# A change to a kernel

A Trainium2 kernel in raw Bass. Each change is traced through the code before it is run; then its result is given, and at the end why.

## The inputs

From the reference program:

~~~python
kernel_name = 'mk_lm_tower_d1_tok_ids1024_r4_e821d6'
~~~

The reference program's inputs, by name, type and shape:

~~~text
x: int32 [8, 512]
L0_tok_codebook: float32 [2048, 256]
L0_tok_W1: float32 [256, 1024]
L0_tok_b1: float32 [1024]
L0_tok_W2: float32 [1024, 256]
L0_tok_b2: float32 [256]
L0_attn_Wq: float32 [128, 1024]
L0_attn_Wk: float32 [128, 256]
L0_attn_Wv: float32 [128, 256]
L0_attn_Wo: float32 [1024, 256]
L0_attn_q_phase_angle: float32 [16]
L0_attn_alibi_log_slopes: float32 [16]
L0_ffn_U1: float32 [256, 64]
L0_ffn_V1: float32 [64, 1024]
L0_ffn_b1: float32 [1024]
L0_ffn_U2: float32 [1024, 64]
L0_ffn_V2: float32 [64, 256]
L0_ffn_b2: float32 [256]
~~~

## The kernel

This version passes the check below. Parts that the changes do not touch are left out, as marked.

~~~python
import concourse.bass as bass
from concourse import mybir
from contextlib import ExitStack
F32 = mybir.dt.float32
F32R = mybir.dt.float32r
I32 = mybir.dt.int32
U32 = mybir.dt.uint32
ALU = mybir.AluOpType
ACT = mybir.ActivationFunctionType
P = 128
ROWS, DIM, HID = 2048, 256, 1024
B, T = 8, 512
NT = T // P
HEADS, D, KVH = 16, 64, 4
REP = HEADS // KVH
PAIRS = HEADS // 2
RANK, FF = 64, 1024
KD = DIM // P
KH = HID // P
# ... lines 20 to 32 left out
def lm_tower(nc, x, codebook, W1, b1, W2, b2, Wq, Wk, Wv, Wo, angle, log_slope, U1, V1, c1, U2, V2, c2, out):
    table = nc.dram_tensor("token_table", (ROWS, ROW), F32, kind="Internal").ap()
    early_rows = nc.dram_tensor("early_rows", (ROWS, DIM + P), F32, kind="Internal").ap()
    early_values = nc.dram_tensor("early_values", (ROWS, KVH * D), F32, kind="Internal").ap()
    with ExitStack() as ctx:
        def sem(name):
            return ctx.enter_context(nc.semaphore(name))
        def sb(name, shape, dt=F32):
            return ctx.enter_context(nc.sbuf_tensor(name, shape, dt))
        ident = sb("ident", [P, P])
        causal = sb("causal", [P, TRI])
        slope = sb("slope", [P, HEADS])
        idx = sb("idx", [P, B, NT], I32)
        wq_hi, wq_lo = sb("wq_hi", [P, HEADS * D], F32R), sb("wq_lo", [P, HEADS * D], F32R)
        wk_hi, wk_lo = sb("wk_hi", [P, KVH, 2, D], F32R), sb("wk_lo", [P, KVH, 2, D], F32R)
        wo_hi, wo_lo = sb("wo_hi", [P, PAIRS, DIM], F32R), sb("wo_lo", [P, PAIRS, DIM], F32R)
        u1_hi, u1_lo = sb("u1_hi", [P, KD, 2, RANK], F32R), sb("u1_lo", [P, KD, 2, RANK], F32R)
        v1_hi, v1_lo = sb("v1_hi", [P, FF], F32R), sb("v1_lo", [P, FF], F32R)
        u2 = sb("u2", [P, KF, RANK])
        v2_hi, v2_lo = sb("v2_hi", [P, DIM], F32R), sb("v2_lo", [P, DIM], F32R)
        c1_col = sb("c1_col", [P, KF])
        c2_row = sb("c2_row", [P, DIM])
        y_hi, y_lo = sb("y_hi", [P, KD, T], F32R), sb("y_lo", [P, KD, T], F32R)
        xn = sb("xn", [P, NT, DIM])
        left_in, right_in, values_in = sem("left_in"), sem("right_in"), sem("values_in")
        tok_hi, tok_lo = y_hi[:, 0, :], y_lo[:, 0, :]
        wv_hi, wv_lo = y_hi[:, 1, 0:KVH * D], y_lo[:, 1, 0:KVH * D]
        scratch = sb("scratch", [P, T])
        tokens = [scratch[:, t * P:(t + 1) * P] for t in range(NT)]
        vals = xn
        ps = ctx.enter_context(nc.psum_tensor("ps", [P, 8 * 512], F32))
        def bank(n):
            return ps[:, n * 512:(n + 1) * 512]
        with ExitStack() as part:
            token_table(nc, part, locals())
        with ExitStack() as part:
            layer(nc, part, locals())
def token_table(nc, part, env):
    g = env
    bank, ident, causal, slope = g["bank"], g["ident"], g["causal"], g["slope"]
    def sem(name):
        return part.enter_context(nc.semaphore(name))
    def sb(name, shape, dt=F32):
        return part.enter_context(nc.sbuf_tensor(name, shape, dt))
    CH = 512
    NC = ROWS // CH
    STEPS = NC * KH
    BEHIND, HID_RING = 2, 4
    w1_f, w2_f = sb("w1_f", [P, KD, HID]), sb("w2_f", [P, KH, DIM])
    w1_hi, w1_lo = sb("w1_hi", [P, KD, HID], F32R), sb("w1_lo", [P, KD, HID], F32R)
    w2_hi, w2_lo = sb("w2_hi", [P, KH, DIM], F32R), sb("w2_lo", [P, KH, DIM], F32R)
    b1_col, b2_row = sb("b1_col", [P, KH]), sb("b2_row", [P, DIM])
    wq_f, rot, rot2 = sb("wq_f", [P, HEADS * D]), sb("rot", [P, HEADS * D]), sb("rot2", [P, HEADS * D])
    wk_f, wv_f, wo_f = sb("wk_f", [P, KVH * D]), sb("wv_f", [P, KVH * D]), sb("wo_f", [P, PAIRS, DIM])
    u1_f, v1_f, v2_f = sb("u1_f", [P, KD, RANK]), sb("v1_f", [P, FF]), sb("v2_f", [P, DIM])
    ang, turns_i, turns = sb("ang", [P, HEADS]), sb("turns_i", [P, HEADS], I32), sb("turns", [P, HEADS])
    sin_t, half, cos_t, inv = sb("sin_t", [P, HEADS]), sb("half", [P, HEADS]), sb("cos_t", [P, HEADS]), sb("inv", [P, HEADS])
    ls = sb("ls", [P, HEADS])
    key_i = g["scratch"][:, :].bitcast(I32)
    rows = sb("rows", [P, 2, NT, DIM])
    ct_hi, ct_lo = sb("ct_hi", [P, 2, KD, CH], F32R), sb("ct_lo", [P, 2, KD, CH], F32R)
    hid = sb("hid", [P, 2, CH])
    hid_hi, hid_lo = sb("hid_hi", [P, HID_RING, CH], F32R), sb("hid_lo", [P, HID_RING, CH], F32R)
    made = sb("made", [P, NT, DIM + P])
    row_stats, row_mv = sb("row_stats", [P, NT, 6]), sb("row_mv", [P, NT, 2])
    var, guess, tmp, power = (sb("row_var", [P, NT]), sb("row_guess", [P, NT]), sb("row_tmp", [P, NT]),
# ... lines 99 to 105 stand in the diff
                                                sem("wv_low"))
    ident_done, pool_step, v_step, trig_in, trig_out = (sem("ident_done"), sem("pool_step"), sem("v_step"),
                                                        sem("trig_in"), sem("trig_out"))
    rest_high = sem("rest_high")
    ct_full, ct_high, ct_low = sem("ct_full"), sem("ct_high"), sem("ct_low")
    hid_full, hid_made, hid_high, hid_low, hid_used = (sem("hid_full"), sem("hid_made"), sem("hid_high"), sem("hid_low"),
                                                       sem("hid_used"))
    row_half, row_kept = sem("row_half"), sem("row_kept")
    half_set, var_done, guess_done = sem("half_set"), sem("var_done"), sem("guess_done")
    pos_normed, tok_normed = sem("pos_normed"), sem("tok_normed")
    tok_full, tok_high, tok_low, v_full, v_kept = (sem("tok_full"), sem("tok_high"), sem("tok_low"), sem("v_full"),
                                                   sem("v_kept"))
    def hid_bank(n):
        return bank(n % 2)
    def ct_bank(k):
        return bank(2 + k)
    def row_bank(t):
# ... lines 123 to 128 stand in the diff
              8: (g["u1_hi"][:, :, :, :], g["u1_lo"][:, :, :, :], twice(flat(u1_f), KD)),
              9: (g["v1_hi"][:, :], g["v1_lo"][:, :], v1_f[:, :]),
# ... lines 131 to 137 stand in the diff
            def load_rows(i):
                if i >= 2:
                    sp.wait_ge(ct_full, KD * (i - 1))
# ... lines 141 to 149 stand in the diff
                sp.dma_start(w2_f[:, 2 * k:2 * k + 2, :], g["W2"][2 * k * P:(2 * k + 2) * P, :]
                             .rearrange("(k p) n -> p k n", p=P)).then_inc(w2_in[k], 16)
            sp.dma_start(b2_row[:, :], g["b2"].partition_broadcast(P)).then_inc(b_in, 16)
            for i in range(1, NC):
# ... lines 154 to 168 stand in the diff
            def step(ins):
                steps[0] += 1
                ins.then_inc(pool_step, 1)
                pool.wait_ge(pool_step, steps[0])
            step(pool.memset(ident[:, :], 0.0))
            pool.affine_select(out=ident[:, :], in_=ident[:, :], compare_op=ALU.not_equal, fill=1.0, base=0,
                               pattern=[[-1, P]], channel_multiplier=1).then_inc(ident_done, 1)
            pool.dma_start(ang[:, :], g["angle"].partition_broadcast(P)).then_inc(ang_in, 16)
            pool.dma_start(ls[:, :], g["log_slope"].partition_broadcast(P)).then_inc(ang_in, 16)
            step(pool.iota(key_i, pattern=[[1, T]], base=0, channel_multiplier=0))
            for q in range(NT):
                n = P * (q + 1)
                step(pool.tensor_copy(causal[:, Q_AT[q]:Q_AT[q] + n], key_i[:, 0:n]))
                step(pool.affine_select(out=causal[:, Q_AT[q]:Q_AT[q] + n], in_=causal[:, Q_AT[q]:Q_AT[q] + n],
# ... lines 183 to 189 stand in the diff
            pool.dma_start(u1_f[:, :, :], g["U1"].rearrange("(k p) n -> p k n", p=P)).then_inc(rest_in, 16)
            pool.dma_start(v1_f[0:RANK, :], g["V1"]).then_inc(rest_in, 16)
            pool.dma_start(v1_f[RANK:P, :], g["V1"]).then_inc(rest_in, 16)
            pool.dma_start(g["u2"][:, :, :], g["U2"].rearrange("(k p) n -> p k n", p=P)).then_inc(rest_in, 16)
# ... lines 194 to 201 left out
            for i in range(NC):
# ... lines 203 to 205 left out
        def _(act):
            def ct_highs(i):
                for k in range(KD):
                    act.wait_ge(ct_full, KD * i + k + 1)
                    if i >= 2:
                        act.wait_ge(hid_full, KH * (i - 1))
                    act.activation(ct_hi[:, i % 2, k, :], ct_bank(k), ACT.Copy).then_inc(ct_high, 1)
            def tok_highs(i):
# ... lines 214 to 216 left out
                act.activation(tok_hi, ct_bank(0), ACT.Copy).then_inc(tok_high, 1)
            def keep_values(i):
                if i >= 1:
                    act.wait_ge(g["values_in"], 16 * i)
                    act.wait_ge(g["right_in"], 16 * i)
                for n in range(2):
                    act.wait_ge(v_full, 2 * i + n + 1)
# ... lines 224 to 238 stand in the diff
                if n == 0:
                    act.wait_ge(b_in, 32)
                act.wait_ge(hid_full, n + 1)
                if n >= 2:
# ... lines 243 to 248 left out
                act.activation(hid_hi[:, n % HID_RING, :], hid[:, n % 2, :], ACT.Copy).then_inc(hid_high, 1)
                if m == 3 and i + 1 < NC:
                    ct_highs(i + 1)
                if i >= 1 and m == TURN_AT:
                    tok_highs(i - 1)
                if i >= 1 and m == VALUES_AT:
                    keep_values(i - 1)
                if n in halves:
                    hi, _, full = halves[n]
                    act.wait_ge(rest_in, 16 * 11)
                    act.activation(hi, full, ACT.Copy).then_inc(rest_high, 1)
        @block.vector
        def _(dve):
# ... lines 262 to 266 left out
            def ct_lows(i):
                for k in range(KD):
                    dve.wait_ge(ct_high, KD * i + k + 1)
                    dve.tensor_tensor(ct_lo[:, i % 2, k, :], ct_bank(k), ct_hi[:, i % 2, k, :].bitcast(F32), ALU.subtract)\
                        .then_inc(ct_low, 1)
# ... lines 272 to 278 stand in the diff
                    else:
                        dve.wait_ge(hid_used, KH * (i + 1))
                    both = g["ps"][:, (4 + 2 * n) * 512:(6 + 2 * n) * 512].rearrange("p (t c) -> p t c", t=2)[:, :, 0:DIM]
                    dve.tensor_tensor(made[:, 2 * n:2 * n + 2, 0:DIM], both,
                                      b2_row[:, :].unsqueeze(1).broadcast_to([P, 2, DIM]), ALU.add).then_inc(row_kept, 1)
            def norm_front(i):
                dve.wait_ge(row_kept, 2 * i + 2)
                if i >= 1:
                    dve.wait_ge(guess_done, i)
                for t in range(NT):
                    ins = dve.bn_stats(row_stats[:, t, :], made[:, t, 0:DIM])
# ... lines 290 to 294 left out
            def norm_back(i):
# ... lines 296 to 300 left out
                for t in range(NT):
                    ins = dve.tensor_scalar(made[:, t, DIM:DIM + P], made[:, t, P:DIM], row_mv[:, t, 0:1],
                                            guess[:, t:t + 1], ALU.subtract, ALU.mult)
# ... lines 304 to 306 left out
                for t in range(NT):
                    ins = dve.tensor_scalar(tokens[t], made[:, t, 0:P], row_mv[:, t, 0:1],
                                            guess[:, t:t + 1], ALU.subtract, ALU.mult)
                ins.then_inc(tok_normed, 1)
            def tok_lows(i):
                dve.wait_ge(tok_high, i + 1)
                dve.tensor_tensor(tok_lo, ct_bank(0), tok_hi.bitcast(F32), ALU.subtract).then_inc(tok_low, 1)
# ... lines 314 to 329 stand in the diff
                    at = slice(2 * n, 2 * n + 2)
                    dve.wait_ge(w2_high, n + 1)
                    dve.tensor_tensor(w2_lo[:, at, :], w2_f[:, at, :], w2_hi[:, at, :].bitcast(F32), ALU.subtract)\
                        .then_inc(w2_low, 1)
# ... lines 334 to 336 left out
                dve.tensor_tensor(hid_lo[:, n % HID_RING, :], hid[:, n % 2, :], hid_hi[:, n % HID_RING, :].bitcast(F32),
                                  ALU.subtract).then_inc(hid_low, 1)
# ... lines 339 to 342 left out
                if m == 3 and i + 1 < NC:
# ... lines 344 to 346 left out
                if i >= 1 and m == TURN_AT:
                    tok_lows(i - 1)
                if n in halves:
                    hi, lo, full = halves[n]
                    dve.wait_ge(rest_high, n - 5)
                    low = dve.tensor_tensor(lo, full, hi.bitcast(F32), ALU.subtract)
                    if n == 6:
                        low.then_inc(wv_low, 1)
                if n == 13:
                    dve.wait_ge(trig_out, 3)
                    step(dve.tensor_tensor(cos_t[:, :], half[:, :], half[:, :], ALU.mult))
                    step(dve.tensor_scalar(cos_t[:, :], cos_t[:, :], -2.0, 1.0, ALU.mult, ALU.add))
                    step(dve.tensor_scalar(slope[:, :], slope[:, :], LEAST_SLOPE, None, ALU.max))
                    step(dve.reciprocal(inv[:, :], slope[:, :]))
# ... lines 361 to 373 left out
                if n == 24:
                    step(dve.tensor_tensor(pairs(rot, 0), pairs(rot, 0), pairs(rot2, 0), ALU.subtract))
# ... lines 376 to 379 left out
                if n == 31:
                    dve.tensor_tensor(g["wq_lo"][:, :], rot[:, :], g["wq_hi"][:, :].bitcast(F32), ALU.subtract)
            keep_rows(NC - 1)
            norm_front(NC - 1)
            norm_back(NC - 1)
        @block.tensor
        def _(pe):
            def turn_rows(i):
                pe.wait_ge(rows_in[i % 2], 16 * (i // 2 + 1))
                if i >= 1:
                    pe.wait_ge(ct_low, KD * i)
                if i >= 3:
                    pe.wait_ge(v_kept, 2 * (i - 2))
                for k in range(KD):
                    for t in range(NT):
                        mm = pe.transpose(ct_bank(k)[:, t * P:(t + 1) * P], rows[:, i % 2, t, k * P:(k + 1) * P], ident[:, :])
                    mm.then_inc(ct_full, 1)
            def first_product(n):
                i, m = divmod(n, KH)
                if m == 0:
                    pe.wait_ge(ct_low, KD * (i + 1))
                if n >= 2:
# ... lines 402 to 409 stand in the diff
                mm.then_inc(hid_full, 1)
            def second_product(n):
                i, m = divmod(n, KH)
                pe.wait_ge(hid_low, n + 1)
                if i == 0:
                    pe.wait_ge(w2_low, m // 2 + 1)
                for t in range(NT):
                    if m == 0 and i >= 1:
                        pe.wait_ge(row_kept, 2 * (i - 1) + t // 2 + 1)
                    at = slice(t * P, (t + 1) * P)
# ... lines 420 to 422 left out
                    mm = pe.matmul(row_bank(t), lo, w2_hi[:, m, :], start=False, stop=m == KH - 1, skip_group_check=True)
                    if m == KH - 1 and t == 1:
                        mm.then_inc(row_half, 1)
                mm.then_inc(hid_used, 1)
            def turn_tokens(i):
                pe.wait_ge(tok_normed, i + 1)
                pe.wait_ge(ct_low, KD * min(i + 3, NC))
                for t in range(NT):
                    mm = pe.transpose(ct_bank(0)[:, t * P:(t + 1) * P], tokens[t], ident[:, :])
                mm.then_inc(tok_full, 1)
            def make_values(i):
                pe.wait_ge(tok_low, i + 1)
                pe.wait_ge(wv_low, 1)
                for t in range(NT):
                    dst = ct_bank(1 - t // 2)[:, t % 2 * DIM:(t % 2 + 1) * DIM]
                    at = slice(t * P, (t + 1) * P)
# ... lines 439 to 445 left out
            for n in range(STEPS + BEHIND):
                if n < STEPS:
                    first_product(n)
                if n % KH == 3 and n // KH + 1 < NC:
                    turn_rows(n // KH + 1)
                if n >= BEHIND:
                    second_product(n - BEHIND)
                if KH <= n < STEPS and n % KH == TURN_AT:
                    turn_tokens(n // KH - 1)
                if KH <= n < STEPS and n % KH == VALUES_AT:
                    make_values(n // KH - 1)
ALL = B * HEADS
SLOTS = ALL + HEADS
O_RING = 10
# ... lines 460 to 472 stand in the diff
        out.append(("y", i - 1, 0))
# ... lines 474 to 480 stand in the diff
            out.append(("w", b, j - 1 - LAG))
        if s == ALL + 1 + LAG:
            out += [("w", b, 0), ("w", b, 1)]
        if j == 8 + LAG:
            out.append(("y", b, 1))
        if j == 9 + LAG:
            out.append(("u", b, 0))
        if j == 10 + LAG:
# ... lines 489 to 492 left out
        if j == 13 + LAG:
            out += [("d", b, 0), ("d", b, 1)]
    return out
def burst(s):
    return ("f", s // HEADS - 1, 0) in second(s)
def two_banks():
    out = []
    for s in range(SLOTS):
        out += [("s", s, j) for j in range(len(UNITS))] * (s < ALL)
        out += [use for use in second(s) if use[0] == "f" and use[2] % 4 < 2]
        out += [("W", B - 1, m) for m in range(2)] * (s == ALL - 1)
# ... lines 504 to 506 left out
def layer(nc, part, env):
    g = env
    ident, causal, slope, bank, idx = g["ident"], g["causal"], g["slope"], g["bank"], g["idx"]
    def sem(name):
        return part.enter_context(nc.semaphore(name))
    def sb(name, shape, dt=F32):
        return part.enter_context(nc.sbuf_tensor(name, shape, dt))
    token_rows = sb("token_rows", [P, 3, NT, ROW])
    h, pos, v_rows = token_rows[:, :, :, 0:DIM], token_rows[:, :, :, DIM:DIM + P], token_rows[:, :, :, DIM + P:ROW]
# ... lines 516 to 523 left out
    q_both = sb("q_both", [P, 4, T], F32R)
    probs = sb("probs", [P, P_RING, TRI])
    least, sums = sb("least", [P, P_RING, NT]), sb("sums", [P, P_RING, NT])
    recip = sums
    turned_sb = sb("turned_sb", [P, 2, TRI])
    o_hi, o_lo = sb("o_hi", [P, O_RING, T], F32R), sb("o_lo", [P, O_RING, T], F32R)
    rank_both = sb("rank_both", [P, T], F32R)
    spare = sb("spare", [P, 1])
    ff = sb("ff", [P, FF_RING, T])
    z_hi, z_lo = y_hi[:, 0, :], y_lo[:, 0, :]
    turn_ps = g["ps"][:, 2 * 512:2 * 512 + TRI]
    o_bank, a_bank, c_bank = bank(5), bank(6), bank(7)
    y_bank = (c_bank, a_bank)
    start, rows_in, stored = sem("start"), sem("rows_in"), sem("stored")
    first_values_in = sem("first_values_in")
    tok_full, tok_high, tok_low, last_full, last_kept = (sem("last_tok_full"), sem("last_tok_high"), sem("last_tok_low"),
                                                         sem("last_full"), sem("last_kept"))
    v_step = sem("v_step")
    var_done, guess_done, xn_done, c2_added = sem("var_done"), sem("guess_done"), sem("xn_done"), sem("c2_added")
    x_full, x_high, x_low = sem("x_full"), sem("x_high"), sem("x_low")
    y_full, y_high, y_low = sem("y_full"), sem("y_high"), sem("y_low")
    q_full, q_high, q_low = sem("q_full"), sem("q_high"), sem("q_low")
    k_full, k_high, k_low = sem("k_full"), sem("k_high"), sem("k_low")
    scored, biased, exped, recip_done, normed = (sem("scored"), sem("biased"), sem("exped"), sem("recip_done"),
                                                 sem("normed"))
    turned, moved, valued = sem("turned"), sem("moved"), sem("valued")
    o_high, o_low = sem("o_high"), sem("o_low")
    w_full, h_added = sem("w_full"), sem("h_added")
    u_full, u_high, u_low = sem("u_full"), sem("u_high"), sem("u_low")
    ff_full, ff_made, ff_used = sem("ff_full"), sem("ff_made"), sem("ff_used")
    z_high, z_low = sem("z_high"), sem("z_low")
    d_full, d_added = sem("d_full"), sem("d_added")
    opening = [("x", 0, 0), ("k", 0, 0), ("q", 0, 0)]
    home = {("x", 0, 0): c_bank, ("q", 0, 0): bank(4)}
    every = [("k", 0, 0)] + [use for s in range(SLOTS) for use in first(s) + second(s)]
    def a_of(*use):
        return home.get(use, a_bank)
    before = {}
    for shared in (lambda kind, m: kind in "qkx" or (kind, m) in (("y", 1), ("f", 2), ("f", 6), ("d", 1)),
                   lambda kind, m: kind == "u" or (kind, m) in (("y", 0), ("g", 0), ("d", 0))):
        uses = [use for use in every if shared(use[0], use[2]) or (use[0] == "w" and use[1] < B - 1 and shared("u", 0))]
        before.update(zip(uses[1:], uses))
    emptied = {"q": lambda p, m: (q_low, 2 * p + 2), "k": lambda c, m: (k_low, c + 1),
               "x": lambda b, m: (x_low, b + 1),
               "w": lambda b, t: (h_added, NT * b + t + 1),
               "y": lambda b, k: (y_low, KD * b + k + 1), "u": lambda b, m: (u_low, b + 1),
# ... lines 570 to 581 left out
    with nc.Block() as block:
        @block.sync
        def _(sp):
            sp.wait_ge(last_kept, 2)
# ... lines 586 to 589 left out
            for b in range(B - 1):
                sp.wait_ge(d_added, 2 * b + 2)
                sp.dma_start(g["out"][b:b + 1, :, :].rearrange("a (t p) n -> p (a t) n", p=P), h[:, b % 3, :, :])\
                    .then_inc(stored, 16)
            for n in range(2):
                sp.wait_ge(d_added, 2 * (B - 1) + n + 1)
                sp.dma_start(g["out"][B - 1:B, 2 * n * P:(2 * n + 2) * P, :].rearrange("a (t p) n -> p (a t) n", p=P),
                             h[:, (B - 1) % 3, 2 * n:2 * n + 2, :]).then_inc(stored, 16)
            sp.wait_ge(stored, 16 * (B + 1))
        @block.gpsimd
        def _(pool):
            def gather(b):
                if b >= 3:
                    pool.wait_ge(stored, 16 * (b - 2))
                if b == 1:
                    pool.wait_ge(g["left_in"], 16 * ROWS // T)
                    pool.wait_ge(g["right_in"], 16 * ROWS // T)
                for t in range(NT):
                    pool.indirect_dma_start(out=token_rows[:, b % 3, t, :], out_offset=None, in_=g["table"],
                                            in_offset=bass.IndirectOffsetOnAxis(ap=idx[:, b, t:t + 1].bitcast(U32), axis=0),
                                            bounds_check=ROWS - 1).then_inc(rows_in, 16)
# ... lines 611 to 618 left out
                ins.then_inc(normed, 1)
            def gather_first(columns, src, signal):
                for t in range(NT):
                    pool.indirect_dma_start(out=token_rows[:, 0, t, columns], out_offset=None, in_=src,
                                            in_offset=bass.IndirectOffsetOnAxis(ap=idx[:, 0, t:t + 1].bitcast(U32), axis=0),
                                            bounds_check=ROWS - 1).then_inc(signal, 16)
            pool.memset(minus_half[:, :], -0.5).then_inc(start, 1)
# ... lines 626 to 637 stand in the diff
                if i >= 1 and j == 8 + LAG:
                    b = i - 1
                    pool.wait_ge(xn_done, norm_no["y", b])
                    pool.tensor_tensor(h[:, b % 3, :, :], h[:, b % 3, :, :],
                                       g["c2_row"][:, :].unsqueeze(1).broadcast_to([P, NT, DIM]), ALU.add)\
                        .then_inc(c2_added, 1)
        @block.scalar
        def _(act):
            def exps(s, m):
# ... lines 647 to 649 left out
                act.activation(at, at, ACT.Exp, bias=least[:, s % P_RING, q:q + 1], scale=-1.0,
                               accum_out=sums[:, s % P_RING, q:q + 1]).then_inc(exped, 1)
            def move(s):
# ... lines 653 to 655 left out
                act.activation(turned_sb[:, s % 2, :], turn_ps, ACT.Copy).then_inc(moved, 1)
            def high(kind, n, m):
                if kind == "q":
                    act.wait_ge(q_full, n + 1)
                    for e in range(2):
# ... lines 661 to 663 left out
                        at = slice(e * D, (e + 1) * D)
                        act.activation(q_both[at, s % 4, :], a_of("q", n, 0)[at, :], ACT.Copy).then_inc(q_high, 1)
                if kind == "k":
# ... lines 667 to 669 left out
                    act.activation(k_hi[:, n % 2, :], a_bank, ACT.Copy).then_inc(k_high, 1)
                if kind == "x":
                    act.wait_ge(x_full, n + 1)
                    act.activation(pos_hi[:, n % 2, :], a_of("x", n, m), ACT.Copy).then_inc(x_high, 1)
                if kind == "y":
                    act.wait_ge(y_full, KD * n + m + 1)
                    if m == 0 and n >= 1:
                        act.wait_ge(d_full, 2 * n)
                    act.activation(y_hi[:, m, :], y_bank[m], ACT.Copy).then_inc(y_high, 1)
                if kind == "u":
                    act.wait_ge(u_full, n + 1)
                    act.activation(rank_both[:, :], c_bank, ACT.Copy).then_inc(u_high, 1)
# ... lines 682 to 688 left out
                if kind == "g" and m == KF - 1:
                    act.wait_ge(ff_used, KF * (n + 1))
                    act.activation(z_hi, c_bank, ACT.Copy).then_inc(z_high, 1)
            def o_part(p):
                act.wait_ge(valued, 2 * p + 2)
# ... lines 694 to 699 stand in the diff
                act.wait_ge(last_full, n + 1)
                act.activation(vals[:, 2 * n:2 * n + 2, :], value_bank(n).rearrange("p (t c) -> p t c", t=2), ACT.Copy)\
                    .then_inc(last_kept, 1)
            for use in opening:
                high(*use)
            for s in range(SLOTS):
                if 1 + LAG <= s < ALL + 1 + LAG and not burst(s - 1):
                    move(s - 1 - LAG)
                for use in first(s):
# ... lines 709 to 712 left out
                if (s - LAG) % 2 == 0 and 2 + LAG <= s <= ALL + LAG:
                    o_part((s - 2 - LAG) // 2)
                if s < ALL:
                    exps(s, NT - 1)
                for use in second(s):
                    high(*use)
                    if use[0] == "f" and use[2] == 5 and s < ALL + LAG:
                        move(s - LAG)
                    if use[0] == "f" and use[2] == KF - 1 and s < ALL:
                        act.activation(spare[:, :], ident[:, 0:1], ACT.Exp)
        @block.vector
        def _(dve):
# ... lines 725 to 742 left out
            def norm_back(name):
# ... lines 744 to 753 left out
                if name[1] >= 1:
                    dve.wait_ge(y_full, KD * name[1])
# ... lines 756 to 775 left out
            def low(kind, n, m):
                if kind == "q":
                    for e in range(2):
                        s = 2 * n + e
                        at, to = slice(e * D, (e + 1) * D), slice((1 - e) * D, (2 - e) * D)
                        dve.wait_ge(q_high, s + 1)
                        dve.tensor_tensor(q_both[to, s % 4, :], a_of("q", n, 0)[at, :], q_both[at, s % 4, :].bitcast(F32),
                                          ALU.subtract).then_inc(q_low, 1)
                if kind == "k":
                    dve.wait_ge(k_high, n + 1)
                    dve.tensor_tensor(k_lo[:, n % 2, :], a_bank, k_hi[:, n % 2, :].bitcast(F32), ALU.subtract)\
                        .then_inc(k_low, 1)
                if kind == "x":
                    dve.wait_ge(x_high, n + 1)
                    dve.tensor_tensor(pos_lo[:, n % 2, :], a_of("x", n, m), pos_hi[:, n % 2, :].bitcast(F32), ALU.subtract)\
                        .then_inc(x_low, 1)
                if kind == "w" and n == B - 1:
                    dve.wait_ge(w_full, NT * n + 2 * m + 2)
                    two = h[:, n % 3, 2 * m:2 * m + 2, :]
                    dve.tensor_tensor(two, last_w(m).rearrange("p (t n) -> p t n", t=2), two, ALU.add).then_inc(h_added, 2)
                elif kind == "w":
                    dve.wait_ge(w_full, NT * n + m + 1)
                    dve.tensor_tensor(h[:, n % 3, m, :], c_bank[:, 0:DIM], h[:, n % 3, m, :], ALU.add).then_inc(h_added, 1)
                if kind == "y":
                    dve.wait_ge(y_high, KD * n + m + 1)
                    dve.tensor_tensor(y_lo[:, m, :], y_bank[m], y_hi[:, m, :].bitcast(F32), ALU.subtract).then_inc(y_low, 1)
                if kind == "u":
                    dve.wait_ge(u_high, n + 1)
                    dve.tensor_tensor(rank_both[D:P, :], c_bank[D:P, :], rank_both[D:P, :].bitcast(F32), ALU.subtract)\
                        .then_inc(u_low, 1)
                if kind == "g" and m == KF - 1:
                    dve.wait_ge(z_high, n + 1)
                    dve.tensor_tensor(z_lo, c_bank, z_hi.bitcast(F32), ALU.subtract).then_inc(z_low, 1)
                if kind == "d":
                    dve.wait_ge(c2_added, n + 1)
                    dve.wait_ge(d_full, 2 * n + m + 1)
                    two = h[:, n % 3, 2 * m:2 * m + 2, :]
                    dve.tensor_tensor(two, d_bank[m].rearrange("p (t n) -> p t n", t=2), two, ALU.add).then_inc(d_added, 1)
            def o_rest(p):
                dve.wait_ge(o_high, p + 1)
                dve.tensor_tensor(o_lo[:, p % O_RING, :], o_bank, o_hi[:, p % O_RING, :].bitcast(F32), ALU.subtract)\
                    .then_inc(o_low, 1)
            dve.wait_ge(start, 1)
            dve.wait_ge(tok_high, 1)
            dve.tensor_tensor(tok_lo, bank(2), tok_hi.bitcast(F32), ALU.subtract).then_inc(tok_low, 1)
            for use in opening:
                low(*use)
            for s in range(SLOTS):
                i, j = divmod(s, HEADS)
                if 1 <= s <= ALL:
                    invert(s - 1)
                if s < ALL:
# ... lines 828 to 833 stand in the diff
                for use in second(s - 1):
                    if use[0] == "y":
                        low(*use)
                if s < ALL:
                    least_of(s, 3)
                if (s - LAG) % 2 == 0 and 2 + LAG <= s <= ALL + LAG:
                    o_rest((s - 2 - LAG) // 2)
                for use in first(s):
                    if use[0] == "y":
                        low(*use)
                for use in second(s - 1):
# ... lines 845 to 851 stand in the diff
                if i >= 1 and j == 7 + LAG:
                    norm_back(("y", i - 1))
        @block.tensor
        def _(pe):
# ... lines 856 to 876 left out
            def turn_rows(dst, src):
                for t in range(NT):
                    mm = pe.transpose(dst[:, t * P:(t + 1) * P], src[:, t, :], ident[:, :])
                return mm
            def last_products(t, pairs):
                tok = slice(t * P, (t + 1) * P)
                dst = last_w(t // 2)[:, (t % 2) * DIM:(t % 2 + 1) * DIM]
                for e in pairs:
                    slot = (PAIRS * (B - 1) + e) % O_RING
# ... lines 886 to 888 left out
                    mm = pe.matmul(dst, o_hi[:, slot, tok], g["wo_lo"][:, e, :], start=False, stop=e == PAIRS - 1,
                                   skip_group_check=True)
                return mm
            def last_ahead(t):
                if t % 2 == 0:
                    ring_opened(("W", B - 1, t // 2))
                pe.wait_ge(o_low, PAIRS * B - 2)
                last_products(t, range(PAIRS - 2))
            def product(kind, n, m):
# ... lines 898 to 904 stand in the diff
                    opened((kind, n, m))
                if kind == "q":
                    cols = slice(2 * n % HEADS * D, (2 * n % HEADS + 2) * D)
                    b = n // PAIRS
                    pe.wait_ge(x_low, b + 1)
                    three(a_of("q", n, 0), [((g["wq_hi"][:, cols], g["wq_lo"][:, cols]), (pos_hi[:, b % 2, :], pos_lo[:, b % 2, :]))])\
                        .then_inc(q_full, 1)
                if kind == "k":
                    b, c = divmod(n, KVH)
                    pe.wait_ge(x_low, b + 1)
                    three(a_bank, [((both(g["wk_hi"], c), both(g["wk_lo"], c)), (pos_hi[:, b % 2, :], pos_lo[:, b % 2, :]))])\
                        .then_inc(k_full, 1)
                if kind == "x":
                    pe.wait_ge(rows_in, 16 * NT * (n + 1))
                    turn_rows(a_of("x", n, m), pos[:, n % 3, :, :]).then_inc(x_full, 1)
                if kind == "w" and n == B - 1:
                    pe.wait_ge(o_low, PAIRS * (n + 1))
                    last_products(2 * m, range(PAIRS - 2, PAIRS))
                    last_products(2 * m + 1, range(PAIRS - 2, PAIRS)).then_inc(w_full, 2)
                elif kind == "w":
                    pe.wait_ge(o_low, PAIRS * (n + 1))
                    tok = slice(m * P, (m + 1) * P)
                    three(c_bank[:, 0:DIM],
                          [((o_hi[:, (PAIRS * n + e) % O_RING, tok], o_lo[:, (PAIRS * n + e) % O_RING, tok]),
                            (g["wo_hi"][:, e, :], g["wo_lo"][:, e, :])) for e in range(PAIRS)]).then_inc(w_full, 1)
# ... lines 930 to 932 left out
                if kind == "u":
                    pe.wait_ge(y_low, KD * (n + 1))
                    three(c_bank, [((both(g["u1_hi"], k), both(g["u1_lo"], k)), (y_hi[:, k, :], y_lo[:, k, :]))
                                   for k in range(KD)]).then_inc(u_full, 1)
                if kind == "f":
                    pe.wait_ge(u_low, n + 1)
                    cols = slice(m * P, (m + 1) * P)
                    dst = f_bank(n, m)
                    pe.matmul(dst, g["v1_hi"][:, cols], rank_both[:, :], start=True, stop=False)
                    pe.matmul(dst, g["v1_lo"][:, cols], rank_both[:, :], start=False, stop=True).then_inc(ff_full, 1)
                if kind == "g":
                    e = KF * n + m
                    pe.wait_ge(ff_made, e + 1)
                    half = slice(m % 2 * D, (m % 2 + 1) * D)
                    pe.matmul(c_bank[half, :], g["u2"][:, m, :], ff[:, e % FF_RING, :], start=m < 2, stop=m >= KF - 2,
                              skip_group_check=True, tile_position=(0, m % 2 * D)).then_inc(ff_used, 1)
                if kind == "d":
                    pe.wait_ge(z_low, n + 1)
                    for t in (2 * m, 2 * m + 1):
                        tok = slice(t * P, (t + 1) * P)
                        mm = three(d_bank[m][:, (t % 2) * DIM:(t % 2 + 1) * DIM],
# ... lines 954 to 968 left out
            def turn(s):
# ... lines 970 to 974 left out
                for k in range(NT):
                    for q in range(k, NT):
                        mm = pe.transpose(turn_ps[:, K_AT[k] + P * (q - k):K_AT[k] + P * (q - k + 1)],
                                          probs[:, s % P_RING, Q_AT[q] + P * k:Q_AT[q] + P * (k + 1)], ident[:, :])
                mm.then_inc(turned, 1)
            def values(s):
                b, n = divmod(s, HEADS)
                if s == 0:
                    pe.wait_ge(first_values_in, 16 * NT)
                elif n == 0:
                    pe.wait_ge(rows_in, 16 * NT * (b + 1))
                if s >= 2:
                    pe.wait_ge(o_low, s // 2)
                pe.wait_ge(moved, s + 2)
                for k in range(NT):
                    for e in range(2):
                        rows = slice(e * D, (e + 1) * D)
# ... lines 992 to 995 left out
            for t in range(NT):
                mm = pe.transpose(bank(2)[:, t * P:(t + 1) * P], tokens[t], ident[:, :])
            mm.then_inc(tok_full, 1)
            pe.wait_ge(tok_low, 1)
            for t in range(NT):
                at, dst = slice(t * P, (t + 1) * P), value_bank(t // 2)[:, t % 2 * DIM:(t % 2 + 1) * DIM]
# ... lines 1002 to 1008 left out
            for s in range(SLOTS):
# ... lines 1010 to 1012 left out
                for use in first(s):
# ... lines 1014 to 1016 left out
                if 2 + LAG <= s < ALL + 1 + LAG and (s - LAG) % 2 == 0:
                    values(s - 2 - LAG)
# ... lines 1019 to 1049 left out
~~~

## The check

Each version is built for the chip and then run in the instruction-level simulator with its race detector on. The run must end, and the outputs must be finite and agree with the reference within bounds. A version can fail by a data race, a semaphore race, a deadlock, NaN or inf, wrong values, a read of memory that it has not written, or a refusal by the build. The simulator fills memory that was never written with NaN and refuses most reads of bytes that still belong to an earlier tile.

## Change 1, to the kernel above

~~~diff
--- before.py
+++ after.py
@@ -99,7 +99,7 @@
                               sb("row_power", [P, NT]))
     tok_hi, tok_lo, wv_hi, wv_lo, tokens, vals = (g["tok_hi"], g["tok_lo"], g["wv_hi"], g["wv_lo"], g["tokens"],
                                                   g["vals"])
-    w1_in, w2_in = [sem(f"w1_in{k}") for k in range(KD)], [sem(f"w2_in{k}") for k in range(4)]
+    w1_in, w2_in = [sem(f"w1_in{k}") for k in range(2 * KD)], [sem(f"w2_in{k}") for k in range(4)]
     rows_in, b_in = [sem(f"rows_in{n}") for n in range(2)], sem("b_in")
     ang_in, wq_in, rest_in, idx_in, early_in = sem("ang_in"), sem("wq_in"), sem("rest_in"), sem("idx_in"), sem("early_in")
     w1_high, w1_low, w2_high, w2_low, wv_low = (sem("w1_high"), sem("w1_low"), sem("w2_high"), sem("w2_low"),
@@ -123,6 +123,8 @@
         return bank(4 + t)[:, 0:DIM]
     def twice(t, n):
         return t.rearrange("p (n d) -> p n d", n=n).unsqueeze(2).broadcast_to([P, n, 2, D])
+    def w1_part(n):
+        return n % KD, slice(n // KD * HID // 2, (n // KD + 1) * HID // 2)
     flat = lambda t: t[:, :, :].rearrange("p a b -> p (a b)")
     halves = {6: (wv_hi, wv_lo, wv_f[:, :]),
               7: (g["wk_hi"][:, :, :, :], g["wk_lo"][:, :, :, :], twice(wk_f[:, :], KVH)),
@@ -131,7 +133,7 @@
               10: (g["v2_hi"][:, :], g["v2_lo"][:, :], v2_f[:, :]),
               11: (g["wo_hi"][:, 0:4, :], g["wo_lo"][:, 0:4, :], wo_f[:, 0:4, :]),
               12: (g["wo_hi"][:, 4:8, :], g["wo_lo"][:, 4:8, :], wo_f[:, 4:8, :])}
-    TURN_AT, VALUES_AT = 5, 7
+    TURN_AT, VALUES_AT = 6, 7
     with nc.Block() as block:
         @block.sync
         def _(sp):
@@ -141,9 +143,10 @@
                 sp.dma_start(rows[:, i % 2, :, :], g["codebook"][i * CH:(i + 1) * CH, :].rearrange("(t p) n -> p t n", p=P))\
                     .then_inc(rows_in[i % 2], 16)
             load_rows(0)
-            for k in range(KD):
-                sp.dma_start(w1_f[:, k, :], g["W1"][k * P:(k + 1) * P, :]).then_inc(w1_in[k], 16)
-                if k == 0:
+            for n in range(2 * KD):
+                k, cols = w1_part(n)
+                sp.dma_start(w1_f[:, k, cols], g["W1"][k * P:(k + 1) * P, cols]).then_inc(w1_in[n], 16)
+                if n == 1:
                     sp.dma_start(b1_col[:, :], g["b1"].rearrange("(k p) -> p k", p=P), allow_slow_non_contiguous=True)\
                         .then_inc(b_in, 16)
             for k in range(4):
@@ -154,15 +157,17 @@
                 load_rows(i)
             for i in range(NC):
                 of_chunk = lambda t: t[i * CH:(i + 1) * CH, :].rearrange("(t p) n -> p t n", p=P)
+                sp.wait_ge(row_kept, 2 * i + 2)
+                sp.dma_start(of_chunk(g["early_rows"])[:, :, 0:DIM], made[:, :, 0:DIM]).then_inc(early_in, 16)
                 sp.wait_ge(pos_normed, i + 1)
-                sp.dma_start(of_chunk(g["early_rows"]), made[:, :, :]).then_inc(early_in, 16)
+                sp.dma_start(of_chunk(g["early_rows"])[:, :, DIM:DIM + P], made[:, :, DIM:DIM + P]).then_inc(early_in, 16)
                 sp.dma_start(of_chunk(g["table"])[:, :, 0:DIM + P], made[:, :, :]).then_inc(g["left_in"], 16)
                 if i < NC - 1:
                     sp.wait_ge(v_kept, 2 * i + 2)
                     sp.dma_start(of_chunk(g["early_values"]), vals[:, :, :]).then_inc(g["values_in"], 16)
                     sp.dma_start(of_chunk(g["table"])[:, :, DIM + P:ROW], vals[:, :, :]).then_inc(g["right_in"], 16)
             sp.wait_ge(idx_in, 16)
-            sp.wait_ge(early_in, 16 * NC)
+            sp.wait_ge(early_in, 32 * NC)
         @block.gpsimd
         def _(pool):
             steps = [0]
@@ -183,7 +188,7 @@
                                         compare_op=ALU.is_ge, fill=MASKED, base=P * q, pattern=[[-1, n]],
                                         channel_multiplier=1))
             pool.memset(power[:, :], -0.5).then_inc(half_set, 1)
-            pool.wait_ge(w1_in[KD - 1], 16)
+            pool.wait_ge(w1_in[2 * KD - 1], 16)
             pool.dma_start(wq_f[:, :], g["Wq"]).then_inc(wq_in, 16)
             pool.dma_start(wk_f[:, :], g["Wk"]).then_inc(rest_in, 16)
             pool.dma_start(wv_f[:, :], g["Wv"]).then_inc(rest_in, 16)
@@ -224,15 +229,17 @@
                     act.activation(vals[:, 2 * n:2 * n + 2, :], ct_bank(1 - n).rearrange("p (t c) -> p t c", t=2),
                                    ACT.Copy).then_inc(v_kept, 1)
             ct_highs(0)
-            for k in range(KD):
-                act.wait_ge(w1_in[k], 16)
-                act.activation(w1_hi[:, k, :], w1_f[:, k, :], ACT.Copy).then_inc(w1_high, 1)
-            act.wait_ge(trig_in, 1)
-            act.activation(sin_t[:, :], ang[:, :], ACT.Sin).then_inc(trig_out, 1)
-            act.activation(half[:, :], ang[:, :], ACT.Sin, scale=0.5).then_inc(trig_out, 1)
-            act.activation(slope[:, :], ls[:, :], ACT.Exp).then_inc(trig_out, 1)
+            for n in range(2 * KD):
+                k, cols = w1_part(n)
+                act.wait_ge(w1_in[n], 16)
+                act.activation(w1_hi[:, k, cols], w1_f[:, k, cols], ACT.Copy).then_inc(w1_high, 1)
             for n in range(STEPS):
                 i, m = divmod(n, KH)
+                if n == 5:
+                    act.wait_ge(trig_in, 1)
+                    act.activation(sin_t[:, :], ang[:, :], ACT.Sin).then_inc(trig_out, 1)
+                    act.activation(half[:, :], ang[:, :], ACT.Sin, scale=0.5).then_inc(trig_out, 1)
+                    act.activation(slope[:, :], ls[:, :], ACT.Exp).then_inc(trig_out, 1)
                 if n < 4:
                     act.wait_ge(w2_in[n], 16)
                     act.activation(w2_hi[:, 2 * n:2 * n + 2, :], w2_f[:, 2 * n:2 * n + 2, :], ACT.Copy).then_inc(w2_high, 1)
@@ -272,7 +279,7 @@
             def keep_rows(i):
                 for n in range(2):
                     if i >= 1:
-                        dve.wait_ge(early_in, 16 * i)
+                        dve.wait_ge(early_in, 32 * i)
                         dve.wait_ge(g["left_in"], 16 * i)
                     if n == 0:
                         dve.wait_ge(row_half, i + 1)
@@ -314,16 +321,17 @@
             pairs = lambda t, e: t[:, :].rearrange("p (h d e) -> p h d e", h=HEADS, e=2)[:, :, :, e]
             wide = lambda t: t[:, :].unsqueeze(2).broadcast_to([P, HEADS, D // 2])
             ct_lows(0)
+            for n in range(2 * KD):
+                k, cols = w1_part(n)
+                dve.wait_ge(w1_high, n + 1)
+                dve.tensor_tensor(w1_lo[:, k, cols], w1_f[:, k, cols], w1_hi[:, k, cols].bitcast(F32), ALU.subtract)\
+                    .then_inc(w1_low, 1)
             dve.wait_ge(ang_in, 32)
             step(dve.tensor_scalar(turns_i[:, :], ang[:, :], 0.15915494309189535, None, ALU.mult))
             step(dve.tensor_copy(turns[:, :], turns_i[:, :]))
             for part_of_turn in (6.28125, 1.93500518798828125e-3, 3.01991598e-7):
                 step(dve.scalar_tensor_tensor(ang[:, :], turns[:, :], -part_of_turn, ang[:, :], ALU.mult, ALU.add))
             dve.tensor_scalar(ang[:, :], ang[:, :], 3.1415925, -3.1415925, ALU.min, ALU.max).then_inc(trig_in, 1)
-            for k in range(KD):
-                dve.wait_ge(w1_high, k + 1)
-                dve.tensor_tensor(w1_lo[:, k, :], w1_f[:, k, :], w1_hi[:, k, :].bitcast(F32), ALU.subtract)\
-                    .then_inc(w1_low, 1)
             for n in range(STEPS):
                 i, m = divmod(n, KH)
                 if n < 4:
@@ -402,8 +410,8 @@
                     pe.wait_ge(hid_made, n - 1)
                 cols = slice(m * P, (m + 1) * P)
                 for k in range(KD):
-                    if n == 0:
-                        pe.wait_ge(w1_low, k + 1)
+                    if n == 0 or n == KH // 2:
+                        pe.wait_ge(w1_low, n // (KH // 2) * KD + k + 1)
                     pe.matmul(hid_bank(n), w1_hi[:, k, cols], ct_hi[:, i % 2, k, :], start=k == 0, stop=False)
                     pe.matmul(hid_bank(n), w1_lo[:, k, cols], ct_hi[:, i % 2, k, :], start=False, stop=False)
                     mm = pe.matmul(hid_bank(n), w1_hi[:, k, cols], ct_lo[:, i % 2, k, :], start=False, stop=k == KD - 1)
@@ -460,13 +468,17 @@
 FF_RING = 4
 LAG = 2
 P_RING = LAG + 1
-def first(s):
-    i, j = divmod(s, HEADS)
+EARLY = 2
+def queries_and_keys(s):
     out = []
     if s % 2 == 0 and s // 2 + 1 < ALL // 2:
         out.append(("q", s // 2 + 1, 0))
     if s % 4 == 1 and (s + 3) // 4 < ALL // REP:
         out.append(("k", (s + 3) // 4, 0))
+    return out
+def first(s):
+    i, j = divmod(s, HEADS)
+    out = [] if s < EARLY else queries_and_keys(s)
     if i + 1 < B and j == 7:
         out.append(("x", i + 1, 0))
     if i >= 1 and j == 8 + LAG:
@@ -474,7 +486,7 @@
     return out
 def second(s):
     i, j = divmod(s, HEADS)
-    out = []
+    out = queries_and_keys(s) if s < EARLY else []
     if i >= 1:
         b = i - 1
         if b < B - 1 and 1 + LAG <= j < 1 + LAG + NT:
@@ -626,12 +638,13 @@
             gather_first(slice(0, DIM + P), g["early_rows"], rows_in)
             pool.wait_ge(g["values_in"], 16 * ROWS // T)
             gather_first(slice(DIM + P, ROW), g["early_values"], first_values_in)
+            gather(1)
             pool.wait_ge(start, 1)
             for s in range(SLOTS):
                 i, j = divmod(s, HEADS)
                 if 1 <= s <= ALL:
                     normalize(s - 1)
-                if i + 1 < B and j == 1:
+                if i >= 1 and i + 1 < B and j == 1:
                     gather(i + 1)
                 if i >= 1 and j == 5 + LAG:
                     root(("y", i - 1))
@@ -694,6 +707,7 @@
                 if p >= O_RING:
                     act.wait_ge(w_full, NT * ((p - O_RING) // PAIRS + 1))
                 act.activation(o_hi[:, p % O_RING, :], o_bank, ACT.Copy).then_inc(o_high, 1)
+            act.activation(spare[:, :], ident[:, 0:1], ACT.Exp)
             act.wait_ge(tok_full, 1)
             act.activation(tok_hi, bank(2), ACT.Copy).then_inc(tok_high, 1)
             for n in range(2):
@@ -828,6 +842,9 @@
                     least_of(s, 0)
                     least_of(s, 1)
                     least_of(s, 2)
+                if 1 <= s <= EARLY:
+                    for use in queries_and_keys(s - 1):
+                        low(*use)
                 for use in first(s):
                     if use[0] != "y":
                         low(*use)
@@ -845,7 +862,7 @@
                     if use[0] == "g":
                         low(*use)
                 for use in second(s):
-                    if use[0] not in "yg":
+                    if use[0] not in "yg" and s >= EARLY:
                         low(*use)
                 if i >= 1 and j == 5 + LAG:
                     norm_front(("y", i - 1))
@@ -898,7 +915,7 @@
                 if kind == "f" and m % 4 < 2:
                     ring_opened((kind, n, m))
                 elif kind == "f" and m == 3:
-                    pe.wait_ge(o_low, min((HEADS * (n + 1) + 10 + LAG - 2 - LAG) // 2 + 1, PAIRS * B))
+                    pe.wait_ge(o_low, min(PAIRS * (n + 1) + 5, PAIRS * B))
                 elif kind == "f" and m == 7:
                     pe.wait_ge(ff_made, KF * n + 4)
                 elif (kind != "g" or m == 0) and (kind != "w" or n < B - 1):
~~~

### Trace

1. Hunks in order.
- `w1_in` grows from 2 to 4 semaphores.
- `w1_part(n)` splits `w1_f`, `w1_hi` and `w1_lo` by k and column half.
- `TURN_AT` goes from 5 to 6.
- Sync loads W1 in four pieces, with b1 after n == 1.
- The `early_rows` store is split into columns 0:256 (after `row_kept`) and 256:384 (after `pos_normed`). The `early_in` counts become 32 per chunk.
- Pool waits on `w1_in[3]`.
- ScalarE makes W1 highs in four parts, and its trig work moves to n == 5.
- DVE waits `early_in` 32*i, and its W1 lows move ahead of the angle work.
- PE waits on `w1_low` at n == 0 and n == 4.
- For s < 2, q and k uses move from `first` to `second`. DVE does their lows in slot s+1.
- `gather(1)` moves ahead of the pool slot loop, touching `token_rows` slot 1 and `rows_in`.
- A `spare` Exp is added at the start of the layer's ScalarE work.
- The `o_low` formula is rewritten.

2. W1 parts. `n % KD, slice(n // KD * HID // 2, ...)` gives n=0: (0, 0:512), n=1: (1, 0:512), n=2: (0, 512:1024), n=3: (1, 512:1024). PE at n=0 waits `w1_low` 1, 2 and uses columns 0:128. Steps 1 to 3 stay below column 512. At n=4 the formula gives 1*2+k+1 = 3, 4 and the columns are 512:640. Later steps follow on the same engine. Each load has its own semaphore and each low waits for its high, so every piece is covered.

3. Trig. DVE finishes its W1 lows, then waits `ang_in` 32 and raises `trig_in`, all before its step loop. ScalarE waits for it at n=5, so there is no cycle: DVE's pre-loop work needs only `w1_high`, which ScalarE gives before its loop. The first printed consumer of the outputs is DVE at n == 13 with `dve.wait_ge(trig_out, 3)`. Lines 361 to 373 are left out, but they come after that wait.

4. Split early store. For chunk i, sync waits `row_kept` 2*i+2, so all four tiles' columns 0:256 are written. Of `made`, the normalisation reads those columns and writes only `made[:, t, DIM:DIM + P]`, disjoint from the first store. The second store waits `pos_normed`.
DVE's `keep_rows(1)` waits `early_in` 32. Can chunk 1's increments help meet that wait? Chunk 1's first store needs `row_kept` 4, which comes after that wait. The same holds at i=2 (64) and i=3 (96). The final wait is 128 = 32*4. The count is unambiguous throughout.

5. `TURN_AT` 6. At n=14 PE issues `turn_tokens(0)`, at n=15 `make_values(0)`, which waits `tok_low` 1. ScalarE and DVE use the same constant at n=14, and ScalarE's `hid_full` 15 is issued by PE before the turn. `turn_tokens` still waits `ct_low`, and `TURN_AT` still precedes `VALUES_AT`. The bank order is kept: rows at m=3, tokens at 6, values at 7. DVE's norm placement (lines 339 to 342 and 344 to 346) is left out. No fault is visible.

6. q/k move. Slot 0: q(1) goes to `second(0)`; slot 1: k(1) goes to `second(1)`. `every` keeps the order x0, k0, q0, q1, k1, q2, so `before` is unchanged.
DVE makes q(1) low in slot 1 after `least_of(1, 2)`, in time for slot 2's scores. It makes k(1) low in slot 2 before `first(2)`, so q(2)'s low follows it. ScalarE makes the q(1) high at the end of slot 0 and the k(1) high at the end of slot 1, both ahead of those lows.
PE's q(2) needs k(1)'s low, which sits behind `least_of(2, 0..2)`. That needs PE to issue those scores before `first(2)`. Lines 1010 to 1012, where they would stand, are left out; no cycle can be shown.
For s ≥ 2 `low` still runs from `second(s)`, and no use is done twice.

7. `o_low`. Old: (16(n+1)+8)//2+1 = 8(n+1)+5. New: 8(n+1)+5. Identical.

8. `spare` Exp. It reads one column of `ident` and writes `spare`, both SBUF fp32. `ident` was finished in the earlier block. The operands are legal and the later writer of `spare` is ScalarE as well.

9. `gather(1)`: does it read a complete table? It waits `left_in` 64 and `right_in` 64. The token block gives `left_in` 4 × 16, and `right_in` 3 × 16 with the last expected from the layer's sync after `last_kept` 2 (lines 586 to 589 left out). The pool already waits for `values_in` 64, which likewise needs the last chunk. `start` is raised by the memset before this point, so DVE can reach the first token low. No deadlock, and slot 1 of `token_rows` has no earlier user.

10. The same move, seen from `rows_in`. `gather_first(slice(0, DIM + P), g["early_rows"], rows_in)` issues four DMAs worth 64. The new `gather(1)` issues four more on the same semaphore, up to 128. PE's x(0) runs `pe.wait_ge(rows_in, 16 * NT * (n + 1))` with n=0, so 64.
Is `gather(1)` held until that wait passes, or until the first four land? The pool's waits between them are `values_in`, `left_in` and `right_in`. The last stores depend on `last_kept`, which follows `last_full`, `tok_low` and `tok_high`. That chain starts from tokens in `scratch`, and no printed link of it waits on `rows_in` or `x_full`.

11. Before the change, `gather(1)` stood in pool slot 1 after `normalize(0)`. Softmax of head 0 needs scores, hence q(0), x(0) and PE's wait at 64, so its increments came after the wait. That order is now gone.
Issue order on the pool queue does not replace it. The Trainium skill's DMA page says a DMA's completion is 16 separate engine increments, that two DMAs through one engine are not ordered, and that two in-flight DMAs sharing a semaphore can fill each other's count. So 64 may mix increments of both gathers while part of `pos` slot 0 is still unwritten.

12. Do other `rows_in` waits share this? x(1) waits 128 in slot 7. `gather(2)` stands in pool slot 17 behind `normalize(16)`, which needs batch 1's x. `values(16)` waits 128 again after PE has already passed that value. Only x(0) at 64 is exposed.

13. Weighing. W1, the early store, trig and the `o_low` rewrite close. The q/k move rests partly on unseen PE lines. The standing fault is the `rows_in` wait at 64, which increments from `gather(1)` can help meet with nothing ordering them after it. The ambiguity is in the dependency structure even if timing usually lands the first gather early. The forecast is a semaphore race on `rows_in`; a data race on `token_rows` slot 0 would be its consequence.

Verdict before the run: it fails with a semaphore race (chance of passing: 24 in 100).

### Result

The version failed with a data race.

~~~text
RaceCondition: Single-core race (core 0)
WRITE(spare) without proper synchronization with prior op READ(made) that updates left_in to 64, but this WRITE only waited on left_in >= 48. The prior op is SDMA packets on HWDGE queue of SP (qSPDynamicHW) engines 0,1,2,3,4,5,6,7,8,9,10,11,12,13,14,15 (#31 on engine 0).
Prior Instruction I-96 :  SP DMACopy out=[dt.float32@token_table_set+983040:[[640, 128], [81920, 4], [1, 384]]] in=[dt.float32@made_set:[[1536, 128], [384, 4], [1, 384]]] queue=qSPDynamicHW mode=Copy oob_is_err=True cce_op=AluOpType.bypass single_packet=False ant_dge_precooked=True  update:S[left_in]+=16
Current Instruction I-2368 : ACT Activation out=[dt.float32@spare_set:[[1, 128], [1, 1]]] in=[dt.float32@ident_set:[[128, 128], [1, 1]], 0, 1, 0] func=ActivationFunctionType.Exp 
~~~

## Trying a fix

The message pairs the ScalarE Exp I-2368, which writes `spare`, with SP's copy I-96, which reads `made` for rows from 983040/640 = 1536 of `token_table`: the chunk 3 store, raising `left_in` to 64. `made` belongs to the first part and `spare` to the second, so their SBUF bytes can coincide. The block's end waits for `early_in`, not that `left_in` store; the Exp inherits only 48. The line before `act.wait_ge(tok_full, 1)` set this off. The repair must supply `left_in` 64 before this write; waiting there keeps the early Exp and every allocation, whereas moving `spare` shifts later tensors. Separately, steps 10 and 11 rightly found the `rows_in` slip: `gather(1)` can help meet x(0)'s wait for 64. It needs ordering after the first gather's increments, hence a pool wait for 64.

~~~diff
--- before.py
+++ after.py
@@ -639,4 +639,5 @@
             pool.wait_ge(g["values_in"], 16 * ROWS // T)
             gather_first(slice(DIM + P, ROW), g["early_values"], first_values_in)
+            pool.wait_ge(rows_in, 16 * NT)
             gather(1)
             pool.wait_ge(start, 1)
@@ -708,4 +709,5 @@
                     act.wait_ge(w_full, NT * ((p - O_RING) // PAIRS + 1))
                 act.activation(o_hi[:, p % O_RING, :], o_bank, ACT.Copy).then_inc(o_high, 1)
+            act.wait_ge(g["left_in"], 16 * ROWS // T)
             act.activation(spare[:, :], ident[:, 0:1], ACT.Exp)
             act.wait_ge(tok_full, 1)
~~~

The first wait covers all four `left_in` increments, so the last read of `made` has ended. Its store is issued in the earlier block, so no cycle forms. The second wait counts exactly the four early-row gathers; the increments of `gather(1)` then follow those counted by x(0)'s wait, and the gathers need nothing from the pool loop. Allocation is unchanged. The remaining risk is a fault in the q/k move, whose TensorE lines are partly left out. Chance of passing: 85 in 100.

The patched version passed the check.

The run confirms that both waits build, finish and agree with the reference; the patched version was not run on a chip. It cures the `spare` fault. It gives up the overlap of the last `left_in` store with the layer's first ScalarE work, token highs included, and holds `gather(1)` until the early rows have landed. No run reported a `rows_in` race or tested that hunk alone, so it is not proven. The code shows no other place to mend.

## Why change 1 failed

The message supplies the deciding rule: a compute engine's write to recycled bytes needs the old reader's completion. The Trainium skill's DMA page adds that only the full completion count shows a DMA has finished. Before the change, the first `spare` write came with an `"f"` use, likely behind pool work that follows the `left_in` 64 wait in `gather(1)`. A chip could store a wrong word in `token_table`, since nothing held ScalarE back; not run.

The trace in hindsight. Step 8 closed the added Exp on operand types, on `ident` being ready and on a later writer of `spare`. It never asked who last used the bytes beneath `spare`. Step 4 counted `early_in` to 128 but did not note that `left_in` 64 stays open at the block's end, and step 9 quoted `left_in` 64 as a wait of the pool alone. With `with ExitStack() as part:` closing before `layer` allocates, the printed lines showed a first write into recyclable memory with no wait for that store. The exact overlap with `made` is only in the message.

Step 6 lists x0 and q0 in `every`, but the printed list starts at `("k", 0, 0)` and holds neither; its order is k0, q1, k1, q2 before and after, so the conclusion that `before` is unchanged stands.

Step 9's "no earlier user" of `token_rows` slot 1 also ignored recycled bytes; its waits on both table semaphores cover the table stores.

Step 3 says that DVE's work before its loop needs only `w1_high`. It also needs `ct_high`, which ScalarE gives before its own loop, and `ang_in`, from loads that Pool issues. No printed wait on that path needs the loops, so the conclusion that there is no cycle stands.

Step 13 forecast a semaphore race on `rows_in`, with the `spare` write absent from its weighing; the run reported a data race on `spare`.

The `rows_in` fault of steps 10 and 11 follows from the printed lines, but no run reported it. It also rests on the left-out lines 586 to 589 and 1002 to 1008 holding no wait that orders `gather(1)` behind the first gather. In the patched version the pool's wait for 64 orders the increments of `gather(1)` after those that x(0)'s wait counts, which makes them safe.

To carry over. When a write is added or moved to the start of a phase that reuses an earlier phase's SBUF, check that it is ordered after every earlier access to the bytes it overwrites. For a DMA its full completion count, waited for by the writing engine or by work that the write is already ordered behind, gives this order.
